# A change to a kernel

A Trainium2 kernel in Tile. Each change is traced through the code before it is run; then its result is given, and at the end why.

## The inputs

From the reference program:

~~~python
kernel_name = 'mk_conv_attn_hybrid_d4_conv_nchw96_1eb0de'
~~~

The reference program's inputs, by name, type and shape:

~~~text
x: float32 [4, 96, 64, 64]
L0_conv_in_norm_g: float32 [96]
L0_conv_in_norm_b: float32 [96]
L0_conv_in_proj_w: float32 [384, 96]
L0_conv_conv_w: float32 [192, 1, 3, 3]
L0_conv_conv_b: float32 [192]
L0_conv_x_proj_w: float32 [4, 38, 192]
L0_conv_dt_w: float32 [4, 192, 6]
L0_conv_dt_b: float32 [4, 192]
L0_conv_A_logs: float32 [768, 16]
L0_conv_Ds: float32 [768]
L0_conv_out_norm_g: float32 [192]
L0_conv_out_norm_b: float32 [192]
L0_conv_out_proj_w: float32 [96, 192]
L1_conv_weight: float32 [96, 96, 3, 3]
L1_conv_bias: float32 [96]
L1_conv_offset_w: float32 [18, 96, 3, 3]
L1_conv_offset_b: float32 [18]
L1_conv_mask_w: float32 [9, 96, 3, 3]
L1_conv_mask_b: float32 [9]
L2_attn_w1: float32 [192, 96]
L2_attn_bn1_gamma: float32 [192]
L2_attn_bn1_beta: float32 [192]
L2_attn_bn1_mean: float32 [192]
L2_attn_bn1_var: float32 [192]
L2_attn_r: float32 [192, 192]
L2_attn_i: float32 [192, 192]
L2_attn_rb: float32 [192]
L2_attn_ib: float32 [192]
L2_attn_w2: float32 [96, 192]
L2_attn_bn2_gamma: float32 [96]
L2_attn_bn2_beta: float32 [96]
L2_attn_bn2_mean: float32 [96]
L2_attn_bn2_var: float32 [96]
L2_ffn_W1: float32 [384, 96]
L2_ffn_b1: float32 [384]
L2_ffn_W2: float32 [96, 384]
L2_ffn_b2: float32 [96]
L3_attn_Wqkv: float32 [96, 288]
L3_attn_bqkv: float32 [288]
L3_attn_Wff: float32 [96, 96]
L3_attn_bff: float32 [96]
L3_ffn_W1: float32 [384, 96]
L3_ffn_b1: float32 [384]
L3_ffn_W2: float32 [96, 384]
L3_ffn_b2: float32 [96]
~~~

## The kernel

This version passes the check below. Parts that the changes do not touch are left out, as marked.

~~~python
from contextlib import ExitStack
import numpy as np
import concourse.bass as bass
import concourse.tile as tile
from concourse import mybir
F32 = mybir.dt.float32
F16 = mybir.dt.float16
BF16 = mybir.dt.bfloat16
F8 = mybir.dt.float8e5
I32 = mybir.dt.int32
U32 = mybir.dt.uint32
AF = mybir.ActivationFunctionType
ALU = mybir.AluOpType
PSUM = bass.MemoryType.PSUM
# ... lines 15 to 19 left out
T = 1024
NT = L // T
CH = 512
NCH = L // CH
# ... lines 24 to 33 left out
def prepare(x, **w):
# ... lines 35 to 130 left out
    head = np.arange(96) // 16
# ... lines 132 to 158 stand in the diff
        self.ends[engine] = max(self.ends[engine], ready) + us
        return self.ends[engine]
    def queue(self, step, ready):
        end = ready
# ... lines 163 to 165 left out
        ends = [end]
        for engine in (DVE, POOL):
            if step.work[engine]:
                ends.append(self.add(engine, step.work[engine], end))
# ... lines 170 to 225 stand in the diff
            self.over = True
            return False
        self.piped = step is None or step is BLOCKED
        if isinstance(step, Step):
            self.ready = net.clock.queue(step, net.clock.now())
        return step is not BLOCKED
class Net:
    def __init__(self, ctx, tc, ins):
# ... lines 234 to 236 left out
        self.dram = ctx.enter_context(tc.tile_pool(name="scratch", bufs=1, space=DRAM))
        self.psum = ctx.enter_context(tc.tile_pool(name="mm", bufs=3, space=PSUM))
# ... lines 239 to 248 left out
        self.minus_one = self.const.tile([128, 1], F32, name="minus_one")
# ... lines 250 to 256 stand in the diff
        self.nc.sync.dma_start(t, src)
        return t
# ... lines 259 to 269 stand in the diff
        last = {}
        why = mybir.DependencyInfo(mybir.DependencyClass.NoSync, mybir.DependencyReason.DATA)
        for ins in list(self.nc.cur_bb.bb.instructions):
            if not ins.is_executable:
                continue
            if ins.engine in last:
                self.tc.add_manual_dep(ins, last[ins.engine], why, reason="program order")
# ... lines 277 to 282 left out
        yield cost(act=1.9)
# ... lines 284 to 286 left out
        yield cost(dve=2.2)
# ... lines 288 to 292 left out
        st = pool.tile([C, NCH, 6], F32, name=f"gnst{key}", tag="gnst")
# ... lines 294 to 299 left out
        yield cost(dve=0.4)
# ... lines 301 to 303 left out
        yield cost(pe=0.3)
# ... lines 305 to 310 left out
        yield cost(dve=1.6)
# ... lines 312 to 314 left out
        yield cost(pe=0.3)
# ... lines 316 to 318 left out
    def centred(self, x, cen, dst, key, pool, bias=None):
# ... lines 320 to 322 left out
        def chain(j):
            cs = slice(j * CH, (j + 1) * CH)
            pc = self.mm(f"lnc{key}_{j}", C)
            nc.tensor.matmul(pc, lhsT=cen, rhs=x[:, cs], start=True, stop=True)
            sq = pool.tile([C, CH], F32, name=f"lnq{key}_{j}", tag="lnq", bufs=2)
            d, view = dst(j)
            if bias is None:
                nc.scalar.activation(sq, pc, AF.Square)
                nc.scalar.copy(d, view(pc))
            else:
                nc.scalar.activation(sq, pc, AF.Square, bias=bias)
                nc.scalar.activation(d, view(pc), AF.Identity, bias=bias)
            yield cost(pe=0.7, act=1.2)
            nc.tensor.matmul(
                var, lhsT=self.selv96[:C, j, :], rhs=sq, start=(j == 0), stop=(j == NCH - 1)
            )
            yield cost(pe=0.7)
        yield from pipe(self, (chain(j) for j in range(NCH)), 2)
# ... lines 341 to 353 left out
    def __init__(self, b, k, step, g, i, q):
        self.b, self.k, self.step, self.g, self.i = b, k, step, g, i
        self.s = i + 4 * q
        self.back = k >= 2
        self.j = NT - 1 - step if self.back else step
        self.n = 8 * g + self.s
        self.key = f"{b}_{k}_{self.j}_{g}_{self.s}"
        self.first_of_block = i == 0 and q == 0
        self.first_of_step = self.first_of_block and g == 0
        self.ts = slice(self.j * T, (self.j + 1) * T)
    def along(self, t):
        return t[:, ::-1] if self.back else t
class Layer0:
    def __init__(self, ctx, net, x1):
        self.net, self.x1 = net, x1
# ... lines 369 to 381 left out
        with tc.tile_pool(name="l0prep", bufs=1) as tp:
# ... lines 383 to 389 left out
        self.u_d = [dram.tile([DI, L], F32, name=f"u{b}") for b in range(B)]
        self.z_d = [dram.tile([DI, L], F32, name=f"z{b}") for b in range(B)]
        self.de_d = [dram.tile([KG, DI, L], F32, name=f"de{b}") for b in range(B)]
        self.du_d = [dram.tile([KG, 3, DI, L], BF16, name=f"du{b}") for b in range(B)]
# ... lines 394 to 400 stand in the diff
        net = self.net
        tc, nc, ins = net.tc, net.nc, net.ins
        with tc.tile_pool(name=f"l0u{b}", bufs=1) as up:
            us = []
            yield from self.inputs(b, up, us)
            with tc.tile_pool(name=f"l0b{b}", bufs=1) as sm:
# ... lines 407 to 411 left out
                yield wait(4.0)
                xdbl = {}
                def chains():
                    yield self.projected(b, 0, us, xp_a, xp_c, sm, xdbl)
                    for j in range(NCH):
                        for ks in ((1,), (0, 1), (3,), (2, 3), (0,), (2,)):
# ... lines 418 to 424 stand in the diff
        xc = up.tile([128, L], F32, name=f"xc{b}", tag="xc")
        us += [xa, xa.rearrange("p (h w) -> p w h", w=W), xc]
# ... lines 427 to 432 left out
        with tc.tile_pool(name=f"l0a{b}", bufs=1) as big:
# ... lines 434 to 436 left out
    def normed_rows(self, b, x, pad, rows, as_rows):
        net = self.net
        tc, nc = net.tc, net.nc
        with tc.tile_pool(name=f"l0n{b}", bufs=2) as sm:
            for edge in (pad[:, 0, :], pad[:, PW - 1, :], pad[:, :, 0], pad[:, :, PW - 1]):
                nc.gpsimd.memset(edge, 0.0)
            yield wait(4.0)
# ... lines 444 to 458 left out
            def chain(j):
                pb = net.spread(rs, j, C, f"0_{b}")
                yield cost(pe=0.9, holds=1)
                r = rows(pad, j)
                nc.vector.tensor_mul(r, r, as_rows(pb))
                yield cost(dve=0.7)
                nc.scalar.activation(r, r, AF.Identity, scale=net.vec(V_ING, C), bias=net.vec(V_INB, C))
                yield cost(act=0.8)
            yield from pipe(self.net, (chain(j) for j in range(NCH)), 3)
    def convolved(self, b, pad, xa, xc, rows, as_rows):
        net = self.net
        tc, nc, ins = net.tc, net.nc, net.ins
        with tc.tile_pool(name=f"l0i{b}", bufs=1) as sm:
# ... lines 472 to 475 left out
            yield wait(4.0)
            xct_v = xc.rearrange("p (w h) -> p h w", h=H)
            def chain(j):
                cs = slice(j * CH, (j + 1) * CH)
                r0 = j * NR
                for g in range(2):
# ... lines 482 to 495 left out
                    else:
                        nc.scalar.activation(xc[:64, cs], pp[:64], AF.Silu, bias=net.vec(V_CBC, 64))
                        nc.scalar.activation(
                            xct_v[64:, r0 : r0 + NR, :],
                            as_rows(pp[64:]),
                            AF.Silu,
# ... lines 502 to 508 stand in the diff
                    nc.tensor.matmul(pz, lhsT=wz[:, c0 : c0 + n], rhs=rows(pad, j), start=True, stop=True)
                    zt = sm.tile([128, CH], F32, name=f"zt{g}_{b}_{j}", tag=f"zt{g}")
# ... lines 511 to 514 left out
                for c0, n, zt in zts:
# ... lines 516 to 523 stand in the diff
        cs = slice(j * CH, (j + 1) * CH)
# ... lines 525 to 538 left out
    def steps(self, b, ks, j, us, dtw, sm, xdbl):
        net = self.net
        nc = net.nc
        cs = slice(j * CH, (j + 1) * CH)
        tk = f"{b}_{j}_" + "".join(str(k) for k in ks)
# ... lines 544 to 549 stand in the diff
            o, m = (pd[64 * q : 64 * q + 64], slice(128, DI)) if both else (pd, slice(0, 128))
            rows = slice(64, 64 + R + 1) if h else slice(2 * NS, 2 * NS + R + 1)
            nc.tensor.matmul(o, lhsT=dtw[rows, q, m], rhs=xdbl[q, j][rows], start=True, stop=True)
        ex = tile_of("ex", 3)
        nc.scalar.activation(ex, pd, AF.Abs)
        nc.scalar.activation(ex, ex, AF.Exp, scale=-1.0)
        lw, w1 = tile_of("lw", 1), tile_of("w1", 1)
# ... lines 557 to 569 stand in the diff
                rl.rearrange("p (w h) -> p w h", h=H),
                us[1][:, j * NR : (j + 1) * NR, :],
            )
        else:
            nc.gpsimd.tensor_mul(ex, rl, us[2 if both else 0][:, cs])
# ... lines 575 to 581 stand in the diff
        nc.gpsimd.tensor_sub(ex, ex, du[:, 0, :])
        yield cost(pool=1.3)
# ... lines 584 to 595 stand in the diff
            for b in range(B)
# ... lines 597 to 604 left out
# ... lines 605 to 611 stand in the diff
                    (u.b, u.k, both, 2 * u.j + h) in self.ready for both in (False, True) for h in range(2)
# ... lines 613 to 615 left out
            if n == 0:
                while loaded < ahead:
                    self.fetch(units[loaded], units[loaded - 1] if loaded else None)
# ... lines 619 to 639 stand in the diff
        b, k, j, g, ts = u.b, u.k, u.j, u.g, u.ts
        c0 = 64 * g
        halves = [slice(j * T + h * CH, j * T + (h + 1) * CH) for h in range(2)]
        if u.first_of_step:
            u.bc = sp.tile([128, 2, T], F32, name=f"bc{u.key}", tag="bc")
# ... lines 645 to 648 left out
                u.state = sp.tile([128, DI // D8], F32, name=f"st{u.key}", tag="st")
# ... lines 650 to 653 left out
        if u.first_of_block:
            u.du = []
            for q in range(2):
                t = sp.tile([96, T], BF16, name=f"du{u.key}_{q}", tag=f"du{q}")
                nc.scalar.dma_start(t, self.du_d[b][k][:, c0 + 32 * q : c0 + 32 * q + 32, ts])
                u.du.append(t)
            u.add = None
            if k == 0 or u.back:
                u.add = sp.tile([128, CH], F32, name=f"ad{u.key}", tag="ad", bufs=1)
                src = self.y_d[b][k - 2] if u.back else self.u_d[b]
                for h in range(2):
                    nc.scalar.dma_start(u.add[64 * h : 64 * h + 64], src[c0 : c0 + 64, halves[h]])
            u.sums = {}
        else:
            u.du, u.add, u.sums = before.du, before.add, before.sums
        self.net.clock.add(ACT, 0.6, self.scanned[1])
        u.da = sp.tile([128, T], F32, name=f"da{u.key}", tag="da", bufs=5)
        src = self.de_d[b][k][c0 + D8 * u.s : c0 + D8 * u.s + D8, ts]
        nc.scalar.dma_start(u.da, src.unsqueeze(0).to_broadcast([NS, D8, T]))
    def decay(self, u):
        u.decayed = self.net.clock.add(ACT, 1.15, 0.0)
        a = u.k * (DI // D8) + u.n
        self.net.nc.scalar.activation(u.da, u.da, AF.Exp, scale=self.al[:, a : a + 1])
# ... lines 677 to 688 left out
    def recur(self, u):
        nc, clock = self.net.nc, self.net.clock
# ... lines 691 to 697 stand in the diff
        )
    def keep(self, u):
        if u.step < NT - 1:
            self.net.clock.add(ACT, 0.2, self.scanned[1])
            last = 0 if u.back else T - 1
# ... lines 703 to 710 stand in the diff
        if u.i == 0:
            py = u.sums["py"] = self.ps.tile([128, CH], F32, name=f"py{u.key}", tag="py")
            if u.add is not None:
                m = self.net.ident if u.back else self.skip[:, u.g, :]
                for q in range(4):
# ... lines 716 to 722 stand in the diff
                    py[p0 : p0 + 32],
                    lhsT=self.fold[:, u.i, :],
                    rhs=hc[:, h * CH : (h + 1) * CH],
                    start=u.add is None and u.i == 0,
                    stop=(u.i == 3),
                )
    def settle(self, u):
        u.sums["yb"] = self.sp.tile([128, CH], F32, name=f"yb{u.key}", tag="yb", bufs=1)
        self.net.clock.add(ACT, 0.6, 0.0)
        self.net.nc.scalar.copy(u.sums["yb"], u.sums["py"])
    def store(self, u):
        yb = u.sums["yb"]
        c0 = 64 * u.g
        for h in range(2):
            hs = slice(u.j * T + h * CH, u.j * T + (h + 1) * CH)
            self.net.nc.sync.dma_start(self.y_d[u.b][u.k][c0 : c0 + 64, hs], yb[64 * h : 64 * h + 64])
        if u.back and u.g == NG - 1:
            self.summed.add((u.b, u.k, u.j))
    def behind(self, b):
        net = self.net
        tc, nc, ins = net.tc, net.nc, net.ins
        HB = 2
        while not all((b, 3, j) in self.summed for j in range(NT)):
# ... lines 746 to 749 left out
        ):
            cen_a, cen_c, wo_a, wo_c = (net.load(q, big) for q in ("cen_a", "cen_c", "wo_a", "wo_c"))
            for j0 in range(NCH - HB, -1, -HB):
                if j0 % (NCH // 2) == NCH // 2 - HB:
# ... lines 754 to 760 left out
                    yield wait(4.0)
# ... lines 762 to 768 left out
                def centred(i):
# ... lines 770 to 776 left out
                    yield wait(5.0)
# ... lines 778 to 781 left out
                    for g, (o, c0, n) in enumerate(((ca, 0, 128), (cc, 128, D2))):
# ... lines 783 to 790 left out
                        nc.tensor.matmul(
# ... lines 792 to 795 left out
# ... lines 796 to 802 stand in the diff
                net.hold(-1)
                def gated(i):
# ... lines 805 to 824 left out
                    yield cost(pool=2.6, new=True)
# ... lines 826 to 838 stand in the diff
        tc, nc = net.tc, net.nc
        self.tables = [net.dram.tile([GE, 4 * C], F32, name=f"table{q}") for q in range(2)]
        self.views = [t.rearrange("(y x) d -> y x d", x=GW) for t in self.tables]
    def cleared(self):
        tc, nc = self.net.tc, self.net.nc
        with tc.tile_pool(name="l1z", bufs=1, side="right") as zp:
# ... lines 845 to 847 left out
            for v in self.views:
                for lo in (0, GW - 2):
                    nc.sync.dma_start(v[lo : lo + 2].rearrange("y x d -> x y d"), zero)
                    yield wait(6.0)
                    nc.sync.dma_start(v[:, lo : lo + 2], zero)
                    yield wait(6.0)
    def image(self, b):
        tc = self.net.tc
        with tc.tile_pool(name=f"l1i{b}", bufs=1, side="right") as ix:
# ... lines 857 to 862 left out
        net = self.net
        tc, nc = net.tc, net.nc
        with tc.tile_pool(name=f"l1o{b}", bufs=1, side="right") as keep:
# ... lines 866 to 868 left out
    def offsets(self, b, om):
        net = self.net
        tc, nc = net.tc, net.nc
        with tc.tile_pool(name=f"l1a{b}", bufs=1, side="right") as pre:
# ... lines 873 to 878 left out
            yield wait(4.0)
# ... lines 880 to 896 left out
            def chunk(j):
                r0 = j * NR
                po = net.mm(f"po{b}_{j}", 27)
                for k in range(9):
                    dy, dx = divmod(k, 3)
                    nc.tensor.matmul(
# ... lines 903 to 906 left out
# ... lines 907 to 916 stand in the diff
                    nc.tensor.transpose(pt[:, q, :], x[:, 128 * t : 128 * t + 128], net.ident[:C, :C])
                pix = pre.tile([128, 4, C], F32, name=f"pix{b}_{j}", tag="pix", bufs=2)
                nc.scalar.copy(pix, pt)
                pm = net.mm(f"pm{b}_{j}")[:, : 4 * 27].rearrange("p (q c) -> p q c", c=27)
# ... lines 921 to 935 stand in the diff
        with tc.tile_pool(name=f"l1p{b}", bufs=1, side="right") as pre:
            base = net.load("base", pre)
            yield wait(4.0)
# ... lines 939 to 977 left out
    def sample(self, b, idx, wt):
        net = self.net
        tc, nc = net.tc, net.nc
        with tc.tile_pool(name=f"l1g{b}", bufs=1, side="right") as gp:
            wdc = gp.tile([C, 9, C], F32, name=f"wdc{b}", tag="wdc")
# ... lines 983 to 988 stand in the diff
                g = gp.tile([128, 9, 4 * C], F32, name=f"g{key}", tag="g", bufs=2)
                for k in range(9):
# ... lines 991 to 996 left out
                    yield cost(pool=1.3, wait=5.0 * (k == 8))
# ... lines 998 to 1000 left out
# ... lines 1001 to 1007 stand in the diff
                    sts[j] = gp.tile([C, 9, 256], F32, name=f"st{b}_{j}", tag="st")
                st = sts[j]
# ... lines 1010 to 1035 stand in the diff
        self.net = net
        wp = ctx.enter_context(tc.tile_pool(name="l2w", bufs=1))
        self.dft1, self.idft1 = (net.load(q, wp) for q in ("dft1", "idft1"))
        self.rbib = wp.tile([65, DI], F32, name="rbib")
        for q in range(2):
            nc.sync.dma_start(self.rbib[64 * q : 64 * q + 1], ins["rbib"][q : q + 1])
        self.w1 = wp.tile([C + 1, DI], F32, name="w1e")
        nc.sync.dma_start(self.w1[:C], ins["w1"])
        self.rows = wp.tile([128, DI], F32, name="rows")
        for q in range(2):
            nc.sync.dma_start(self.rows[64 * q : 64 * q + 64], ins["rdid"][q : q + 1].partition_broadcast(64))
        self.w2 = wp.tile([C + 1, 2, C], F32, name="w2e")
        nc.sync.dma_start(self.w2[:C], ins["w2"])
        self.yt = wp.tile([C + 1, 8, 64], F32, name="yt")
    def prepare(self, tp):
        net = self.net
# ... lines 1052 to 1058 left out
        yield wait(6.0)
# ... lines 1060 to 1068 left out
        yield cost(dve=1.6)
# ... lines 1070 to 1075 left out
        yield cost(dve=1.6)
    def one_matrix(self, d, matrix, key):
        nc = self.net.nc
        def chain(c0):
            pt = self.net.mm(f"f{key}_{c0}").rearrange("p (c j) -> p c j", j=64)
            for c in range(8):
                for part in range(2):
                    nc.tensor.matmul(
                        pt[64 * part : 64 * part + 64, c, :],
                        lhsT=d[:, :, c0 + c],
                        rhs=matrix[:, 64 * part : 64 * part + 64],
                        start=True,
                        stop=True,
                    )
                if c == 3:
                    yield cost(pe=0.8, holds=1)
            nc.scalar.copy(d[:, :, c0 : c0 + 8], pt.rearrange("p c j -> p j c"))
            yield cost(pe=0.8, act=0.7)
        yield from pipe(self.net, (chain(c0) for c0 in range(0, C, 8)), 2)
    def run(self, b, t):
        net = self.net
        tc, nc = net.tc, net.nc
        with tc.tile_pool(name=f"l2b{b}", bufs=1) as big:
# ... lines 1099 to 1106 left out
    def half(self, key, g, tv, t, pool, big):
        net = self.net
# ... lines 1109 to 1112 left out
        def hidden(m):
# ... lines 1114 to 1125 left out
            if m == 0:
                for p in (0, 64):
# ... lines 1128 to 1134 stand in the diff
            nc.sync.dma_start(m2, net.ins["dft2"][:, k : k + 4, :])
            yield wait(5.0, new=True)
# ... lines 1137 to 1141 left out
        yield from pipe(self.net, (second(k) for k in range(0, 64, 4)), 4)
        yield from self.one_matrix(d, self.idft1, f"2_{key}")
        to = t.rearrange("c (n1 n2) -> c n2 n1", n2=64)
# ... lines 1145 to 1151 stand in the diff
            yt = self.yt
            nc.scalar.copy(yt[:C], pt)
# ... lines 1154 to 1163 stand in the diff
    )
    rs = net.rstd
    def chain(j):
        cs = slice(j * CH, (j + 1) * CH)
        pb = net.spread(rs, j, C, key)
# ... lines 1169 to 1175 stand in the diff
        self.net, self.n = net, n
        wp = ctx.enter_context(tc.tile_pool(name=f"f{n}w", bufs=1))
        self.w1 = wp.tile([C, 4 * C], F8, name=f"w1q{n}")
        self.w2 = wp.tile([128, 3, C], F8, name=f"w2q{n}")
        q = wp.tile([128, 4], F8, name=f"bq{n}")
        nc.vector.tensor_copy(q[:, 0:3], net.vecs[:, b1 : b1 + 3], saturate=False)
        nc.vector.tensor_copy(q[:, 3:4], net.vecs[:, b2 : b2 + 1], saturate=False)
        self.bias = wp.tile([128, 4], F32, name=f"bias{n}")
        nc.vector.tensor_copy(self.bias, q)
    def prepare(self, tp):
        net, n = self.net, self.n
        w1, w2 = net.load(f"f{n}w1", tp), net.load(f"f{n}w2", tp)
        yield wait(6.0)
        net.nc.gpsimd.tensor_copy(self.w1, w1, saturate=False)
        net.nc.gpsimd.tensor_copy(self.w2, w2, saturate=False)
        yield cost(pool=1.5)
    def run(self, b, t):
        net, n = self.net, self.n
        tc, nc = net.tc, net.nc
        with tc.tile_pool(name=f"fb{n}_{b}", bufs=1) as big, tc.tile_pool(name=f"fs{n}_{b}", bufs=2) as pool:
# ... lines 1196 to 1228 stand in the diff
        wp = ctx.enter_context(net.tc.tile_pool(name="l3w", bufs=1))
        self.wkv, self.wqT, self.wff, self.heads = (net.load(q, wp) for q in ("wkv", "wqT", "wff", "heads"))
    def run(self, b, t):
        net = self.net
        tc, nc = net.tc, net.nc
        with tc.tile_pool(name=f"l3b{b}", bufs=1) as big, tc.tile_pool(name=f"l3s{b}", bufs=2) as pool:
# ... lines 1235 to 1239 left out
            def keys_and_values(m):
                pk = net.mm(f"pk{b}_{m}")[:, : 2 * C].rearrange("p (s c) -> p s c", c=C)
                nc.tensor.matmul(pk, lhsT=tl[:, 128 * m : 128 * m + 128], rhs=self.wkv, start=True, stop=True)
                kv = pool.tile([128, 2, C], F32, name=f"kv{b}_{m}", tag="kv", bufs=3)
                nc.scalar.copy(kv, pk)
# ... lines 1245 to 1251 stand in the diff
            yield cost(dve=0.3)
# ... lines 1253 to 1262 left out
            def chunk(j):
                cs = slice(j * CH, (j + 1) * CH)
                po = net.mm(f"p3{b}_{j}", C)
                nc.tensor.matmul(po, lhsT=m2, rhs=tl[:, cs], start=True, stop=True)
# ... lines 1267 to 1273 stand in the diff
        self.ffn2 = Ffn(ctx, net, 2, V_F2B1, V_F2B2)
        self.ffn3 = Ffn(ctx, net, 3, V_F3B1, V_F3B2)
        self.attn = LinearAttention(ctx, net)
        self.fourier = Fourier(ctx, net)
    def prepare(self):
        with self.net.tc.tile_pool(name="l23t", bufs=1) as tp:
            for layer in (self.ffn2, self.ffn3, self.fourier):
                yield from layer.prepare(tp)
    def image(self, b):
        net = self.net
        while b not in self.net.sampled:
            yield BLOCKED
        with net.tc.tile_pool(name=f"t{b}", bufs=1) as tp:
            t = tp.tile([C, L], F32, name=f"t{b}", tag="t")
            net.nc.sync.dma_start(t, self.x2[b])
            yield wait(4.0)
# ... lines 1290 to 1296 left out
    net.x1 = x1
def layer1(net, x1, x2):
    net.x2 = x2
def layers23(net, x2, out):
    with ExitStack() as ctx:
        l0 = Layer0(ctx, net, net.x1)
        l1 = Layer1(ctx, net, net.x1, x2)
        def ends():
            yield from l0.before(0)
            l23 = Layers23(ctx, net, x2, out)
            yield from l23.prepare()
            yield from l0.before(1)
            yield from l0.before(2)
            yield from l0.before(3)
            for b in range(B):
                yield from l23.image(b)
        def middle():
            yield from l1.cleared()
# ... lines 1315 to 1324 stand in the diff
            if not go():
                clock.own += 0.5
        for goes in l0.scan():
# ... lines 1328 to 1330 left out
            if clock.own is not None:
                clock.ends[DVE] = max(clock.ends[DVE], clock.own)
# ... lines 1333 to 1338 stand in the diff
def kernel(**inputs):
# ... lines 1340 to 1349 left out
        net = Net(ctx, tc, ins)
# ... lines 1351 to 1358 left out
~~~

## The check

Each version is built for the chip and then run in the instruction-level simulator with its race detector on. The run must end, and the outputs must be finite and agree with the reference within bounds. A version can fail by a data race, a semaphore race, a deadlock, NaN or inf, wrong values, a read of memory that it has not written, or a refusal by the build. The simulator fills memory that was never written with NaN and refuses most reads of bytes that still belong to an earlier tile. Tile gives a tile its slot at its first write; tiles of one tag take their slots in the order in which the code first writes them, while other ready work may be reordered; a deadlock over slots is found when the kernel is built.

## Change 1, to the kernel above

~~~diff
--- before.py
+++ after.py
@@ -132,27 +132,32 @@
     a["heads"] = ((head[:, None] == head[None]) * 0.25).astype(f)
     return a
 class Step:
-    def __init__(self, work, wait=0.0, holds=0, new=False):
+    def __init__(self, work, wait=0.0, holds=0, new=False, takes="", frees=""):
         self.work, self.wait, self.holds, self.new = work, wait, holds, new
-def cost(pe=0.0, dve=0.0, act=0.0, pool=0.0, holds=0, new=False, wait=0.0):
-    return Step((pe, dve, act, pool), wait, holds, new)
-def wait(us, new=False):
-    return Step((0.0,) * 4, us, 0, new)
-NOTHING = wait(0.0)
+        self.takes, self.frees = takes.split(), frees.split()
+def cost(pe=0.0, dve=0.0, act=0.0, pool=0.0, **more):
+    return Step((pe, dve, act, pool), **more)
+def wait(us=0.0, **more):
+    return Step((0.0,) * 4, us, **more)
+NOTHING = wait()
 BLOCKED = object()
 PE, DVE, ACT, POOL = range(4)
 AHEAD = (1.0, 1.5, 3.0, 2.0)
-BESIDE = 5.0
+BESIDE = 6.0
 class Clock:
     def __init__(self):
         self.ends = [0.0] * 4
         self.own = 0.0
-        self.beside = 0.0
+        self.idle, self.beside = 0.0, 0.0
     def now(self):
         return self.ends[DVE] if self.own is None else self.own
-    def has_room(self, work):
+    def has_room(self, work, ready):
         now = self.now()
+        idle = self.idle if self.own is None else self.own
         if self.own is None and work[DVE] and self.beside >= BESIDE:
+            return False
+        first = next((e for e in (PE, ACT, DVE, POOL) if work[e]), None)
+        if ready > (now if first is None else max(self.ends[first], idle)):
             return False
         return all(not w or e <= now + a for w, e, a in zip(work, self.ends, AHEAD))
     def add(self, engine, us, ready):
@@ -170,56 +175,63 @@
         self.beside += step.work[DVE]
         return max(ends) + step.wait
 class Chain:
-    def __init__(self, steps, number, ready):
-        self.steps, self.number, self.ready = steps, number, ready
-        self.done, self.holds, self.new = 0, 0, True
-        self.kind = steps.gi_code.co_name
-def pipe(net, chains, width, every=1):
+    def __init__(self, steps, ready):
+        self.steps, self.ready = steps, ready
+        self.done, self.holds, self.new, self.takes = 0, 0, True, []
+        self.kind = steps.gi_code
+def pipe(net, chains, width, every=0, **tiles):
     chains, active = iter(chains), []
     clock, known, more = net.clock, net.known, True
-    end, started = clock.now(), 0
+    end, free = clock.now(), tiles
     while True:
         if more and len(active) < width:
             steps = next(chains, None)
             if steps is None:
                 more = False
             else:
-                active.append(Chain(steps, started, clock.now()))
-                started += 1
+                active.append(Chain(steps, clock.now()))
                 continue
         if not active:
             break
         for n, chain in enumerate(active):
-            if chain.ready > clock.now() or (chain.new and not net.has_bank()):
+            if chain.new and not net.has_bank():
                 continue
-            if any(a.done <= chain.done + every * (chain.number - a.number) for a in active[:n]):
+            if any(a.done <= chain.done + every for a in active[:n]):
                 continue
-            if clock.has_room(known.get((chain.kind, chain.done), (1.0,) * 4)):
+            if not all(free[tag] for tag in chain.takes):
+                continue
+            if clock.has_room(known.get((chain.kind, chain.done), (1.0,) * 4), chain.ready):
                 break
         else:
             yield BLOCKED
             continue
+        for tag in chain.takes:
+            free[tag] -= 1
         step = next(chain.steps, None)
         if step is None:
             net.hold(-chain.holds)
             active.remove(chain)
             end = max(end, chain.ready)
             continue
+        for tag in step.frees:
+            free[tag] += 1
         known[chain.kind, chain.done] = step.work
         chain.ready = clock.queue(step, chain.ready)
         chain.done += 1
         net.hold(step.holds - chain.holds)
-        chain.holds, chain.new = step.holds, step.new
+        chain.holds, chain.new, chain.takes = step.holds, step.new, step.takes
         yield None
     yield wait(max(0.0, end - clock.now()))
 class Stream:
     def __init__(self, net, work):
         self.net, self.work, self.ready, self.over, self.piped = net, work, 0.0, False, False
+        self.held = 0
     def step(self):
         net = self.net
+        net.stream = self
         if self.over or self.ready > net.clock.now():
             return False
-        if not self.piped and not (net.has_bank() and net.clock.has_room((1.0,) * 4)):
+        if not self.piped and not (net.has_bank() and net.clock.has_room((1.0,) * 4, self.ready)):
             return False
         step = next(self.work, False)
         if step is False:
@@ -250,7 +262,8 @@
         nc.vector.memset(self.minus_one, -1.0)
         self.exp_and_log()
         self.sampled = set()
-        self.clock, self.known, self.held = Clock(), {}, 0
+        self.clock, self.known, self.streams, self.stream = Clock(), {}, [], None
+        self.own_banks = None
     def load(self, name, pool, tag=None):
         src = self.ins[name]
         t = pool.tile(list(src.shape), F32, name="w_" + name, tag=tag or "w_" + name)
@@ -259,11 +272,14 @@
     def vec(self, col, n=128, p0=0):
         return self.vecs[p0 : p0 + n, col : col + 1]
     def mm(self, name, p=128):
-        return self.psum.tile([128, CH], F32, name=name, tag="mm")[:p]
+        own = self.own_banks and self.stream is self.streams[0]
+        return (self.own_banks if own else self.psum).tile([128, CH], F32, name=name, tag="mm")[:p]
     def has_bank(self):
-        return self.held < 3
+        if self.own_banks:
+            return self.stream.held < (5 if self.stream is self.streams[0] else 3)
+        return sum(stream.held for stream in self.streams) < 3
     def hold(self, n):
-        self.held += n
+        self.stream.held += n
     def exp_and_log(self):
         self.nc.scalar.preload_act_table_set("natural_log_exp_and_others")
     def in_program_order(self):
@@ -394,7 +410,8 @@
         self.bc_d = [dram.tile([KG, 2 * NS, L], F32, name=f"bcd{b}") for b in range(B)]
         self.y_d = [dram.tile([KG, DI, L], F32, name=f"y{b}") for b in range(B)]
         self.sp = ctx.enter_context(tc.tile_pool(name="l0s", bufs=2))
-        self.ps = ctx.enter_context(tc.tile_pool(name="l0q", bufs=1, space=PSUM))
+        self.banks = ctx.enter_context(ExitStack())
+        self.ps = self.banks.enter_context(tc.tile_pool(name="l0q", bufs=1, space=PSUM))
         self.ready, self.summed = set(), set()
         self.scanned = (0.0, 0.0)
     def before(self, b):
@@ -418,7 +435,7 @@
                             yield self.steps(b, ks, j, us, dtw, sm, xdbl)
                         if j + 1 < NCH:
                             yield self.projected(b, j + 1, us, xp_a, xp_c, sm, xdbl)
-                yield from pipe(self.net, chains(), 4, every=3)
+                yield from pipe(self.net, chains(), 5, every=2, ex=3, lw=1, rl=2, du=2)
     def inputs(self, b, up, us):
         tc, nc, ins = self.net.tc, self.net.nc, self.net.ins
         xa = up.tile([128, L], F32, name=f"xa{b}", tag="xa")
@@ -502,7 +519,7 @@
                             bias=net.vec(V_CBC, 64, 64),
                         )
                     net.exp_and_log()
-                    yield cost(pe=1.5, act=4.0, new=True)
+                    yield cost(pe=1.5, act=4.0, new=True, takes="zt" if g else "")
                 zts = []
                 for g, (c0, n) in enumerate(((0, 128), (128, D2))):
                     pz = net.mm(f"pz{g}_{b}_{j}", n)
@@ -516,8 +533,8 @@
                     nc.sync.dma_start(self.z_d[b][c0 : c0 + n, cs], zt[:n])
                 nc.sync.dma_start(self.u_d[b][:128, cs], xa[:, cs])
                 nc.sync.dma_start(self.u_d[b][128:, cs], xc[:64, cs])
-                yield NOTHING
-            yield from pipe(self.net, (chain(j) for j in range(NCH)), 2, every=7)
+                yield wait(frees="zt")
+            yield from pipe(self.net, (chain(j) for j in range(NCH)), 2, zt=1)
     def projected(self, b, j, us, xp_a, xp_c, sm, xdbl):
         net = self.net
         nc = net.nc
@@ -544,6 +561,7 @@
         both = len(ks) == 2
         def tile_of(name, bufs):
             return sm.tile([128, CH], F32, name=f"{name}{tk}", tag=name, bufs=bufs)
+        yield wait(new=True, takes="ex lw")
         pd = net.mm(f"pd{tk}")
         for k in ks:
             h, q = divmod(k, 2)
@@ -557,13 +575,13 @@
         nc.scalar.activation(lw, ex, AF.Ln, bias=net.one)
         nc.scalar.activation(w1, ex, AF.Identity, bias=net.one)
         nc.scalar.activation(w1, w1, AF.Identity, bias=net.minus_one)
-        yield cost(pe=1.8 if both else 0.9, act=3.4, holds=1)
+        yield cost(pe=1.8 if both else 0.9, act=3.4, holds=1, takes="rl")
         rl = tile_of("rl", 2)
         nc.vector.scalar_tensor_tensor(rl, pd, 0.0, lw, ALU.max, ALU.add)
         nc.gpsimd.tensor_sub(w1, w1, ex)
         yield cost(dve=0.7, pool=1.35)
         nc.vector.tensor_sub(rl, rl, w1)
-        yield cost(dve=1.4)
+        yield cost(dve=1.4, frees="lw")
         if not both and ks[0] % 2:
             nc.gpsimd.tensor_mul(
                 ex.rearrange("p (w h) -> p w h", h=H),
@@ -575,7 +593,7 @@
         parts = ((0, 64, ks[0], 128), (64, 128, ks[1], 128)) if both else ((0, 128, ks[0], 0),)
         for p0, p1, k, c0 in parts:
             nc.sync.dma_start(self.de_d[b][k][c0 : c0 + p1 - p0, cs], rl[p0:p1])
-        yield cost(pool=1.4)
+        yield cost(pool=1.4, takes="du", frees="rl")
         du = sm.tile([128, 3, CH], BF16, name=f"du{tk}", tag="du", bufs=2)
         nc.scalar.copy(du[:, 0, :], ex)
         yield cost(act=0.6)
@@ -584,12 +602,12 @@
         nc.scalar.copy(du[:, 1, :], ex)
         yield cost(act=0.6)
         nc.vector.tensor_sub(du[:, 2, :], ex, du[:, 1, :])
-        yield cost(dve=1.2)
+        yield cost(dve=1.2, frees="ex")
         for p0, p1, k, c0 in parts:
             dst = self.du_d[b][k][:, c0 : c0 + p1 - p0, cs]
             nc.sync.dma_start(dst.rearrange("s c t -> c s t"), du[p0:p1])
         self.ready.update((b, k, both, j) for k in ks)
-        yield NOTHING
+        yield wait(frees="du")
     def scan(self):
         units = [
             Unit(b, k, step, g, i, q)
@@ -605,7 +623,7 @@
         clock = self.net.clock
         def at(m):
             return units[m] if 0 <= m < len(units) else None
-        for n in range(len(units) + 6):
+        for n in range(len(units) + 7):
             for m in range(loaded, min(n + ahead + 1, len(units))):
                 u = units[m]
                 while not all(
@@ -619,21 +637,22 @@
                     loaded += 1
                 self.decay(at(0))
                 self.inflow(at(0))
-            if n % 2 == 0 and at(n - 4) is not None:
-                self.total(at(n - 4), at(n - 3))
-            for stage, m in ((self.inflow, n + 1), (self.decay, n + 1)):
+            if n % 2 == 1 and at(n - 5) is not None:
+                self.total(at(n - 5), at(n - 4))
+            for stage, m in ((self.inflow, n + 1), (self.decay, n + 1), (self.keep, n - 1)):
                 if at(m) is not None:
                     stage(at(m))
             if loaded < len(units):
                 self.fetch(units[loaded], units[loaded - 1])
                 loaded += 1
-            for stage, m in ((self.keep, n - 1), (self.recur, n), (self.weigh, n - 1)):
+            for stage, m in ((self.recur, n), (self.weigh, n - 2)):
                 if at(m) is not None:
                     stage(at(m))
-            if n % 2 == 1 and at(n - 5) is not None and at(n - 5).i == 3:
-                self.settle(at(n - 5))
             if n % 2 == 0 and at(n - 6) is not None and at(n - 6).i == 3:
-                self.store(at(n - 6))
+                self.settle(at(n - 6))
+            if n % 2 == 1 and at(n - 7) is not None and at(n - 7).i == 3:
+                self.store(at(n - 7))
+            clock.idle = self.scanned[1]
             yield True
     def fetch(self, u, before):
         sp, nc = self.sp, self.net.nc
@@ -691,7 +710,7 @@
         clock.add(DVE, 1.22, u.spread)
         self.scanned = (self.scanned[1], clock.add(DVE, 2.33, u.decayed))
         nc.vector.tensor_mul(u.db, u.db, u.bc[:, 0, :])
-        u.hh = self.sp.tile([128, T], F32, name=f"hh{u.key}", tag="hh", bufs=3)
+        u.hh = self.sp.tile([128, T], F32, name=f"hh{u.key}", tag="hh", bufs=6)
         first = 0.0 if u.step == 0 else u.state[:, u.n : u.n + 1]
         nc.vector.tensor_tensor_scan(
             u.along(u.hh), u.along(u.da), u.along(u.db), first, ALU.mult, ALU.add
@@ -703,8 +722,7 @@
             self.net.nc.scalar.copy(u.state[:, u.n : u.n + 1], u.hh[:, last : last + 1])
     def weigh(self, u):
         u.weighed = self.net.clock.add(POOL, 2.45, self.scanned[0])
-        u.hc = self.sp.tile([128, T], F32, name=f"hc{u.key}", tag="hc", bufs=3)
-        self.net.nc.gpsimd.tensor_mul(u.hc, u.hh, u.bc[:, 1, :])
+        self.net.nc.gpsimd.tensor_mul(u.hh, u.hh, u.bc[:, 1, :])
     def total(self, u, v):
         nc = self.net.nc
         self.net.clock.add(PE, 1.6, max(u.weighed, v.weighed))
@@ -716,7 +734,7 @@
                     qs = slice(32 * q, 32 * q + 32)
                     nc.tensor.matmul(py[qs], lhsT=m[:, qs], rhs=u.add, start=True, stop=False)
         py = u.sums["py"]
-        for q, hc in enumerate((u.hc, v.hc)):
+        for q, hc in enumerate((u.hh, v.hh)):
             for h in range(2):
                 p0 = 64 * h + 32 * q
                 nc.tensor.matmul(
@@ -796,7 +814,7 @@
                             stop=(i == HB - 1 and g == 1),
                         )
                         yield cost(pe=0.7, new=True)
-                yield from pipe(self.net, (centred(i) for i in range(HB)), 3, every=2)
+                yield from pipe(self.net, (centred(i) for i in range(HB)), 2)
                 rstd = op.tile([8, CH], F32, name=f"rs{b}_{j0}", tag="rs", bufs=1)
                 nw = op.tile([8, CH], F32, name=f"nw{b}_{j0}", tag="nw", bufs=1)
                 yield from net.inv_sqrt_steps(rstd, var, nw, 8)
@@ -826,13 +844,13 @@
                     po = net.mm(f"po{b}_{j}", C)
                     nc.tensor.matmul(po, lhsT=wo_a, rhs=ca[:, i, :], start=True, stop=False)
                     nc.tensor.matmul(po, lhsT=wo_c, rhs=cc[:, i, :], start=False, stop=True)
-                    yield cost(pe=1.4, holds=1)
+                    yield cost(pe=1.4, holds=1, takes="xo")
                     xo = op.tile([C, CH], F32, name=f"xo{b}_{j}", tag="xo", bufs=1)
                     nc.vector.tensor_add(xo, po, xr)
                     yield cost(dve=0.7)
                     nc.sync.dma_start(self.x1[b][:, cs], xo)
-                    yield NOTHING
-                yield from pipe(self.net, (gated(i) for i in range(HB)), 4, every=2)
+                    yield wait(frees="xo")
+                yield from pipe(self.net, (gated(i) for i in range(HB)), 2, xo=1)
 class Layer1:
     def __init__(self, ctx, net, x1, x2):
         self.net, self.x1, self.x2 = net, x1, x2
@@ -907,10 +925,10 @@
                         stop=(k == 8),
                     )
                     if k in (2, 5):
-                        yield cost(pe=1.5, holds=1)
+                        yield cost(pe=1.5, holds=1, takes="oc" if k == 5 else "")
                 oc = pre.tile([27, CH], F32, name=f"oc{b}_{j}", tag="oc")
                 nc.scalar.activation(oc, po, AF.Identity, bias=net.vec(V_OMB, 27))
-                yield cost(pe=1.5, act=0.7, new=True)
+                yield cost(pe=1.5, act=0.7, new=True, takes="pix")
                 pt = net.mm(f"pt{b}_{j}")[:, : 4 * C].rearrange("p (q c) -> p q c", c=C)
                 for q in range(4):
                     t = 4 * j + q
@@ -921,15 +939,15 @@
                 for q in range(4):
                     nc.tensor.transpose(pm[:, q, :], oc[:, 128 * q : 128 * q + 128], net.ident[:27, :27])
                 nc.scalar.copy(om[:, 4 * j : 4 * j + 4, :], pm)
-                yield cost(pe=1.6, act=0.8)
+                yield cost(pe=1.6, act=0.8, frees="oc")
                 for q in range(4):
                     dy, dx = divmod(q, 2)
                     for r in range(2):
                         y0 = 2 + r0 + r - dy
                         dst = v[y0 : y0 + 7 : 2, 2 - dx : 2 - dx + W, q * C : (q + 1) * C]
                         nc.sync.dma_start(dst.rearrange("t w d -> w t d"), pix[64 * r : 64 * r + 64])
-                yield NOTHING
-            yield from pipe(self.net, (chunk(j) for j in range(NCH)), 3, every=3)
+                yield wait(frees="pix")
+            yield from pipe(self.net, (chunk(j) for j in range(NCH)), 3, oc=1, pix=2)
     def positions(self, b, om, idx, wt):
         net = self.net
         tc, nc = net.tc, net.nc
@@ -983,6 +1001,7 @@
             nc.sync.dma_start(wdc, net.ins["wdc"])
             sts = {}
             def tile_of_pixels(t):
+                yield wait(takes="g")
                 key = f"{b}_{t}"
                 j, q = divmod(t, 2)
                 cs = slice(j * 256, (j + 1) * 256)
@@ -1001,7 +1020,7 @@
                 yield cost(dve=4.5)
                 s1 = g[:, :, : 2 * C]
                 nc.vector.tensor_add(s1, s1, g[:, :, 2 * C :])
-                yield cost(dve=2.1)
+                yield cost(dve=2.1, takes="s2" if q else "s2 st")
                 s2 = gp.tile([128, 9, C], F32, name=f"s2{key}", tag="s2")
                 nc.vector.tensor_add(s2, s1[:, :, :C], s1[:, :, C:])
                 if q == 0:
@@ -1010,26 +1029,27 @@
                 if q == 1:
                     xr = gp.tile([C, 256], F32, name=f"xr1_{b}_{j}", tag="xr")
                     nc.sync.dma_start(xr, self.x1[b][:, cs])
-                yield cost(dve=1.2, new=True)
+                yield cost(dve=1.2, new=True, frees="g")
                 for k0 in (0, 3, 6):
                     pt = net.mm(f"ps{key}_{k0}", C)[:, : 3 * 128].rearrange("p (k t) -> p k t", t=128)
                     for k in range(3):
                         nc.tensor.transpose(pt[:, k, :], s2[:, k0 + k, :], net.ident)
                     nc.scalar.copy(st[:, k0 : k0 + 3, 128 * q : 128 * q + 128], pt)
-                    yield cost(pe=1.0, act=0.5, new=True)
+                    yield cost(pe=1.0, act=0.5, new=True, frees="s2" if k0 == 6 else "")
                 if q == 0:
                     return
                 po = net.mm(f"pd{b}_{j}", C)[:, :256]
                 for k in range(9):
                     nc.tensor.matmul(po, lhsT=wdc[:, k, :], rhs=st[:, k, :], start=(k == 0), stop=(k == 8))
                     if k % 3 == 2:
-                        yield cost(pe=1.1, holds=1)
+                        last = k == 8
+                        yield cost(pe=1.1, holds=1, takes="xo" if last else "", frees="st" if last else "")
                 xo = gp.tile([C, 256], F32, name=f"xo1_{b}_{j}", tag="xo")
                 nc.vector.scalar_tensor_tensor(xo, po, net.vec(V_L1B, C), xr, ALU.add, ALU.add)
                 yield cost(dve=0.5)
                 nc.sync.dma_start(self.x2[b][:, cs], xo)
-                yield NOTHING
-            yield from pipe(self.net, (tile_of_pixels(t) for t in range(4 * NCH)), 4, every=9)
+                yield wait(frees="xo")
+            yield from pipe(self.net, (tile_of_pixels(t) for t in range(4 * NCH)), 4, g=2, s2=1, st=1, xo=1)
 class Fourier:
     def __init__(self, ctx, net):
         tc, nc, ins = net.tc, net.nc, net.ins
@@ -1128,7 +1148,7 @@
                     first = d[p : p + 1, 0, :]
                     nc.vector.tensor_add(first, first, self.rbib[p : p + 1, ch])
             yield cost(dve=0.6)
-        yield from pipe(self.net, (hidden(m) for m in range(0, 64, 4)), 2)
+        yield from pipe(self.net, (hidden(m) for m in range(0, 64, 4)), 3)
         yield from self.one_matrix(d, self.dft1, f"1_{key}")
         def second(k):
             m2 = pool.tile([128, 4, 128], F32, name=f"m2{key}_{k}", tag="m2", bufs=4)
@@ -1145,7 +1165,7 @@
         def last(m):
             m2 = pool.tile([128, 8, 64], F32, name=f"i2{key}_{m}", tag="m2", bufs=4)
             nc.sync.dma_start(m2, net.ins["idft2"][:, m : m + 8, :])
-            yield wait(5.0, new=True)
+            yield wait(5.0, new=True, takes="yt")
             pt = net.mm(f"yp{key}_{m}", C).rearrange("p (q k) -> p q k", k=64)
             for q in range(8):
                 nc.tensor.matmul(pt[:, q, :], lhsT=d[:, m + q, :], rhs=m2[:, q, :], start=True, stop=True)
@@ -1154,10 +1174,10 @@
             yield cost(pe=1.1, act=0.6, new=True)
             po = net.mm(f"o{key}_{m}", C).rearrange("p (q k) -> p q k", k=64)
             nc.tensor.matmul(po, lhsT=self.w2[:, g, :], rhs=yt, start=True, stop=True)
-            yield cost(pe=0.8, holds=1)
+            yield cost(pe=0.8, holds=1, frees="yt")
             nc.vector.tensor_add(to[:, m : m + 8, :], to[:, m : m + 8, :], po)
             yield cost(dve=1.25)
-        yield from pipe(self.net, (last(m) for m in range(0, 64, 8)), 3, every=2)
+        yield from pipe(self.net, (last(m) for m in range(0, 64, 8)), 4, yt=1)
 def normed(net, t, tl, key, pool):
     yield from net.centred(
         t, net.cen96, lambda j: (tl[:C, j * CH : (j + 1) * CH], plain), key, pool
@@ -1169,7 +1189,7 @@
         yield cost(pe=0.9, holds=1)
         net.nc.vector.tensor_mul(tl[:C, cs], tl[:C, cs], pb)
         yield cost(dve=0.7)
-    yield from pipe(net, (chain(j) for j in range(NCH)), 2)
+    yield from pipe(net, (chain(j) for j in range(NCH)), 3)
 class Ffn:
     def __init__(self, ctx, net, n, b1, b2):
         nc, tc = net.nc, net.tc
@@ -1196,33 +1216,34 @@
             tl = big.tile([C, L], F32, name=f"fl{n}_{b}", tag="tl")
             yield from normed(net, t, tl, f"f{n}_{b}", pool)
             def chunk(j):
+                yield wait(takes="xq")
                 cs = slice(j * CH, (j + 1) * CH)
                 key = f"f{n}_{b}_{j}"
                 xq = pool.tile([C, CH], F8, name=f"xq{key}", tag="xq")
                 nc.gpsimd.tensor_copy(xq, tl[:, cs], saturate=False)
-                yield cost(pool=0.8, new=True)
+                yield cost(pool=0.8, new=True, takes="h16")
                 h16 = pool.tile([128, 3, CH], F16, name=f"h16{key}", tag="h16")
-                h8 = pool.tile([128, 3, CH], F8, name=f"h8{key}", tag="h8")
                 for g in range(3):
                     ph = net.mm(f"ph{key}_{g}")
                     nc.tensor.matmul(ph, lhsT=self.w1[:, 128 * g : 128 * g + 128], rhs=xq, start=True, stop=True)
                     nc.scalar.copy(h16[:, g], ph)
-                yield cost(pe=1.6, act=1.8)
+                yield cost(pe=1.6, act=1.8, frees="xq")
                 for g in range(3):
                     nc.scalar.activation(h16[:, g], h16[:, g], AF.Relu, bias=self.bias[:, g : g + 1])
-                yield cost(act=2.1)
+                yield cost(act=2.1, takes="h8")
+                h8 = pool.tile([128, 3, CH], F8, name=f"h8{key}", tag="h8")
                 nc.gpsimd.tensor_copy(h8, h16, saturate=False)
-                yield cost(pool=1.5, new=True)
+                yield cost(pool=1.5, new=True, takes="o16", frees="h16")
                 po = net.mm(f"po{key}", C)
                 for g in range(3):
                     nc.tensor.matmul(po, lhsT=self.w2[:, g, :], rhs=h8[:, g], start=(g == 0), stop=(g == 2))
                 o16 = pool.tile([C, CH], F16, name=f"o16{key}", tag="o16")
                 nc.scalar.copy(o16, po)
                 nc.scalar.activation(o16, o16, AF.Identity, bias=self.bias[:C, 3:4])
-                yield cost(pe=1.6, act=1.3)
+                yield cost(pe=1.6, act=1.3, frees="h8")
                 nc.vector.tensor_add(t[:, cs], t[:, cs], o16)
-                yield cost(dve=1.0)
-            yield from pipe(self.net, (chunk(j) for j in range(NCH)), 3, every=2)
+                yield cost(dve=1.0, frees="o16")
+            yield from pipe(self.net, (chunk(j) for j in range(NCH)), 4, xq=2, h16=2, h8=2, o16=2)
 class LinearAttention:
     def __init__(self, ctx, net):
         self.net = net
@@ -1245,7 +1266,7 @@
                 yield cost(pe=0.45, act=0.4)
                 nc.tensor.matmul(pa, lhsT=kv[:, 1, :], rhs=kv[:, 0, :], start=(m == 0), stop=(m == 31))
                 yield cost(pe=0.4)
-            yield from pipe(self.net, (keys_and_values(m) for m in range(32)), 2)
+            yield from pipe(self.net, (keys_and_values(m) for m in range(32)), 3)
             vk = pool.tile([C, C], F32, name=f"vk{b}", tag="vk")
             nc.vector.tensor_mul(vk, pa, self.heads)
             net.hold(-1)
@@ -1267,7 +1288,7 @@
                 yield cost(pe=0.7, holds=1)
                 nc.vector.scalar_tensor_tensor(t[:, cs], po, net.vec(V_BFF, C), t[:, cs], ALU.add, ALU.add)
                 yield cost(dve=0.8)
-            yield from pipe(self.net, (chunk(j) for j in range(NCH)), 2)
+            yield from pipe(self.net, (chunk(j) for j in range(NCH)), 3)
 class Layers23:
     def __init__(self, ctx, net, x2, out):
         self.net, self.x2, self.out = net, x2, out
@@ -1315,10 +1336,10 @@
             for b in range(B):
                 yield from l0.behind(b)
                 yield from l1.image(b)
-        streams = [Stream(net, ends()), Stream(net, middle())]
+        streams = net.streams = [Stream(net, ends()), Stream(net, middle())]
         clock = net.clock
         def go():
-            return any([stream.step() for stream in streams])
+            return any([stream.step() for stream in reversed(streams)])
         def alone():
             if clock.own is None:
                 clock.own = max(clock.ends)
@@ -1333,6 +1354,8 @@
                 clock.own = None
             while go():
                 pass
+        l0.banks.close()
+        net.own_banks = ctx.enter_context(net.tc.tile_pool(name="own", bufs=5, space=PSUM))
         while not all(stream.over for stream in streams):
             alone()
         net.in_program_order()
~~~

### Trace

1. The diff, hunk by hunk.
- `Step`, `cost`, `wait`: gain `takes` and `frees`; `BESIDE` becomes 6.0.
- `Clock.has_room`: takes `ready` and adds `idle`.
- `pipe`: `every` defaults to 0 and counters per tag are added.
- `Stream`, `Net`: `held` becomes per stream; `own_banks` is added.
- `Layer0`: `l0q` sits in its own ExitStack, and the steps take `ex`, `lw`, `rl`, `du`. `convolved` takes `zt`.
- `scan`: `total` moves from n-4 to n-5, `weigh` from n-1 to n-2, `keep` goes ahead of `fetch`, `settle` is at n-6 and `store` at n-7.
- `recur`, `weigh`: `hh` gets 6 slots and is multiplied in place; `hc` is gone.
- `behind`, `offsets`, `sample`, Fourier, `normed`, `Ffn`, attention: widths change and counters replace `every`.
- End: `l0.banks.close()`, then a pool `own` of 5 PSUM banks.

2. Is `hh` overwritten before `keep` reads its last column? `keep` for unit m runs in trip m+1. `weigh` for m runs in trip m+2 and is a later access to the same tile, which Tile orders. The scan reads `u.state`, not the old `hh`. GpSimd multiplies two SBUF tensors, which is legal. Closed.

3. Are six `hh` slots enough? Unit m is written in trip m. For even m, `total(m, m+1)` runs in trip m+5, before `recur(m+5)`. The slot is wanted again by unit m+6 in trip m+6. For odd m, the reader runs in trip m+4. At most five are live. `weigh(m+1)` ran in trip m+3, so `total` reads weighted values.

4. Do the last trips finish? Units with i == 3 and q == 0 have m % 8 == 6. Their `total` is at m+5 (odd n), `settle` at m+6 (even) and `store` at m+7 (odd). The last such m is len-2, so its store falls at len+5, inside `range(len + 7)`. The next block's `py` is written in trip m+7, after `settle` at m+6. Correct.

5. `u.add` has `tag="ad", bufs=1`. Its readers are the matmuls of `total` for i == 0. Previously the first unit m of a block was totalled in trip m+4; now it is in trip m+5. The next block's `ad` is written by `nc.scalar.dma_start` inside `fetch(m+8)`. Trip n fetches unit n+ahead, because trip 0 preloads `ahead` units. The value of `ahead` is in the left-out lines.

6. What do the printed lines say of `ahead`? `da` has 5 slots, and trip n fetches before `recur(n)`, so units n to n+ahead are live and `ahead` is at most 4 for a build that passes. `fetch` charges ACT with `self.scanned[1]`, the end of the scan of unit n-1. That is the wait for the slot of unit n-1, which fits 5 slots with `ahead` 4. With 3, the reused slot would be that of n-2, which is `scanned[0]`. The value 4 is likely but not printed.

7. With `ahead` 4, unit m+8 is fetched in trip m+4. Old order in that trip: `total(m)` first, then the fetch, so the slot has its last reader already ahead of it. New order: the fetch in trip m+4, and `total(m)` in trip m+5. The DMA on the ACT queue needs the only `ad` slot, whose last reader is written after it. Take m=0, if its k were 0: trip 4 would write `ad` of unit 8, while trip 5 issues `total(0, 1)`.

8. Is that already a cycle? PE alone could reach `total(0)`, because `weigh(1)` was issued in trip 3. But `in_program_order` adds an edge between consecutive instructions of each engine. Between the two trips the side streams run `go()`. Any side ACT instruction after the DMA, followed by a PE instruction that needs its result or a bank it frees, closes a loop: DMA waits for `total`, `total` waits for earlier PE work, that PE work waits for ACT, and ACT waits for the DMA. Side chains such as matmul, `scalar.copy`, then the next matmul on three banks make this common over many blocks. With `ahead` 3 the fetch is in trip m+5 after `total`, and the suspicion falls.

9. `offsets` with `every=0`: chunk A takes `oc`, releases its `po` bank, then needs a new bank for `pt`. B and C may each hold `po` and wait for `oc`. If the other stream keeps one accumulator, the sum of `held` is 3, so `has_bank()` refuses A while B and C wait for A's `oc`. The old `every=3` let B start only when A had done four steps. The other stream's new banks are refused too. This may stall both streams: while `scan` waits for `self.ready` that is an endless loop, otherwise the switch to `own_banks` lifts it. Whether it arises depends on timing.

10. Steps in `Layer0`: `w1` has one slot and its last read is in the step that frees `lw`, so `lw` guards both. `xdbl` is read when a step chain has done 1, which needs the `projected` chain at 4 or more, equal to the old threshold. `zt`, `xq`, `h16`, `h8`, `o16`, `yt` are taken before the first write and freed after the last reader is issued. Closed.

11. PSUM space: `mm` holds 3 banks and `own` 5, which is all 8 once `l0q` is closed. All scan users of `l0q` have been issued by then. A tile that stream 0 still holds in `mm` at the switch is no longer counted against stream 1, a further slot risk that depends on timing.

12. Weighing: the arithmetic, the in-place `hh` and the trip indices hold. The exposed place is the single `ad` slot, whose reader moved one trip later while its next write did not, under forced order per engine. It depends on an unprinted `ahead` that the `da` slots and the clock suggest is 4. The bank and `oc` stall points the same way. The forecast is a slot deadlock found at build, with a pass left open if `ahead` is smaller.

Verdict before the run: it deadlocks (chance of passing: 42 in 100).

### Result

The version deadlocked.

~~~text
DeadlockException: Deadlock detected!
Tile py0_3_3_0_0_3501 (needed by I-3502, InstMatmult from kernel.py::735) is waiting for a slot of tag 'py' of pool 'l0q' (bufs=1); all of that tag's slots are held by py0_1_3_2_0_3351.
Tile ad0_3_3_1_0_3483 (needed by I-3484, InstDMACopy from kernel.py::684) is waiting for a slot of tag 'ad' of pool 'l0s' (bufs=1); all of that tag's slots are held by ad0_3_3_0_0_3329.
If the tiles on a line above must be live at the same time, raise bufs= for their tag or give some of them another tag.
  line 1372, in kernel: with tile.TileContext(nc) as tc, ExitStack() as ctx:
~~~

## Trying a fix

Step 7 found it. `ad0_3_3_1_0` waits for `ad0_3_3_0_0`, whose reader, behind `py0_3_3_0_0`, waits for `settle` of `py0_1_3_2_0`; that ACT copy is issued after the new `ad` DMA. Loading `ad` with the block's second unit puts it behind `total`.

~~~diff
--- before.py
+++ after.py
@@ -678,11 +678,11 @@
                 u.du.append(t)
             u.add = None
-            if k == 0 or u.back:
-                u.add = sp.tile([128, CH], F32, name=f"ad{u.key}", tag="ad", bufs=1)
+            u.sums = {}
+        else:
+            if before.first_of_block and (k == 0 or u.back):
+                before.add = sp.tile([128, CH], F32, name=f"ad{u.key}", tag="ad", bufs=1)
                 src = self.y_d[b][k - 2] if u.back else self.u_d[b]
                 for h in range(2):
-                    nc.scalar.dma_start(u.add[64 * h : 64 * h + 64], src[c0 : c0 + 64, halves[h]])
-            u.sums = {}
-        else:
+                    nc.scalar.dma_start(before.add[64 * h : 64 * h + 64], src[c0 : c0 + 64, halves[h]])
             u.du, u.add, u.sums = before.du, before.add, before.sums
         self.net.clock.add(ACT, 0.6, self.scanned[1])
~~~

With likely `ahead` 4, unit m+9 is fetched in trip m+5, after `total(m, m+1)` has read the old `ad`. The new tile is attached to unit m+8 well before its `total` in trip m+13. The clock's charges and the SBUF total stay as they were. The remaining risk is a hidden slot deadlock in the side streams, above all over `mm` banks at the switch to `own_banks`, or a space refusal not yet reached. Chance of passing: 80 in 100.

The patched version passed the check.

The run confirms that the `ad` cycle is gone and that no slot deadlock on the `mm` banks or space refusal lay behind it; the patched version was not run on a chip. The patch cures the fault and keeps `total` in its new trip. It gives up one trip of lead on the `ad` load. The trip numbers rest on `ahead` 4, a left-out value that the forecast marks as likely.

## Why change 1 failed

The rule comes from the reuse of slots and program order per engine: a write that waits for a slot must not stand, on its engine, ahead of an instruction that the slot's last reader needs. Before the change, with a block starting at unit m, the previous block's `settle` fell in trip m+3 and the block's `total` at the head of trip m+4, ahead of that trip's fetch.

On a chip. The build stops while the instructions are being ordered, so no program exists and nothing reaches a chip.

The trace in hindsight. Steps 5 and 7 decided it: the `ad` write in trip m+4 ahead of its slot's last reader in trip m+5.

Step 8 missed the closing link. It looked to "Any side ACT instruction", but the reported link is `settle` of the previous block, in the same trip after the fetch. Its example, m=0, has no previous block, so `py` is free there and the link does not show. Step 4 had placed that `settle` but only checked it against the next `py`.

Step 6 inferred `ahead`, whose value is in unprinted lines, from the `da` slots and the clock. Its `da` bound proves little, since a DMA could simply wait for `recur(n)`. The order of the trips supports the value: 5 would have put the fetch before the previous block's `settle` and the block's `total` in the passing kernel, and 3 would leave no inversion in the failing one.

The places that step 9 (`oc`) and step 11 (the uncounted bank) suspected stand unchanged in the patched version, so neither stopped that build.

To carry over. When a software pipeline's stages are moved by a trip, list for each tag the trip and in-trip position of the write that reuses a slot, the slot's last reader and the instruction that frees each slot that reader needs. Then look for a write queued on one engine ahead of an instruction that the slot's last reader needs, directly or to free such a slot. Tags with one slot leave the least room.
